# A change to a kernel

A Trainium2 kernel in Tile for eight cores. Each change is traced through the code before it is run; then its result is given, and at the end why.

## The inputs

From the reference program:

~~~python
kernel_name = 'mk_seq_postln_d1_jaxref_r8_f0c93c'
~~~

The reference program's inputs, by name, type and shape, before any split over the cores:

~~~text
L0_attn_x: bfloat16 [8, 512, 256]
L0_attn_Wq: bfloat16 [16, 256, 16]
L0_attn_bq: bfloat16 [16, 16]
L0_attn_Wk: bfloat16 [16, 256, 16]
L0_attn_bk: bfloat16 [16, 16]
L0_attn_Wv: bfloat16 [16, 256, 16]
L0_attn_bv: bfloat16 [16, 16]
L0_attn_Wo: bfloat16 [256, 256]
L0_attn_bo: bfloat16 [256]
L0_ffn_gate_w: bfloat16 [256, 768]
L0_ffn_up_w: bfloat16 [256, 768]
L0_ffn_down_w: bfloat16 [768, 256]
L0_ffn_gate_scale: bfloat16 [768]
L0_ffn_up_scale: bfloat16 [768]
L0_ffn_down_scale: bfloat16 [256]
~~~

## The kernel

This version passes the check below. Lines that stand in the diff are not repeated here, as marked.

~~~python
from concourse import mybir
import concourse.bass as bass
from concourse.masks import make_identity
F32 = mybir.dt.float32
BF = mybir.dt.bfloat16
I32 = mybir.dt.int32
U16 = mybir.dt.uint16
ALU = mybir.AluOpType
ACT = mybir.ActivationFunctionType
# ... lines 10 to 15 stand in the diff
        "L0_attn_x": (ALL, None, None),
        "L0_ffn_gate_w": ("hbm", ("core_a", "core_b")),
        "L0_ffn_up_w": ("hbm", ("core_a", "core_b")),
        "L0_ffn_down_w": (None, ALL),
        "L0_ffn_gate_scale": (("core_a", "core_b"),),
        "L0_ffn_up_scale": (("core_a", "core_b"),),
        "L0_ffn_down_scale": (ALL,),
# ... lines 23 to 44 stand in the diff
        freed_by = {}
        for n, o in ops.items():
# ... lines 47 to 55 stand in the diff
            for d in o["deps"]:
                if d not in end:
                    return None
                t = max(t, end[d] + (self.HOP if o["eng"] != "none" else 0))
            need = {}
            for tag, key in o["acq"]:
                i = len(allocs[tag]) + need.get(tag, 0) - self.caps[tag]
                need[tag] = need.get(tag, 0) + 1
                if i >= 0:
                    if i >= len(allocs[tag]):
                        return None
                    for f in freed_by[allocs[tag][i]]:
                        if f not in end:
                            return None
                        t = max(t, end[f] + self.HOP)
            return t
        todo = list(ops)
        while todo:
            cand = {}
            for n in todo:
                t = earliest(n)
                if t is not None:
                    cand.setdefault(ops[n]["eng"], []).append((t, n))
            assert cand, [n for n in todo][:12]
            eng = min(cand, key=lambda e: min(cand[e])[0])
            t0 = min(cand[eng])[0]
            best = max(
                (c for c in cand[eng] if c[0] <= t0 + 0.1),
                key=lambda c: prio[c[1]] + ops[c[1]]["bias"] - 2.0 * (c[0] - t0)
                + (0.3 if ops[c[1]]["mode"] == mode.get(eng) else 0.0),
# ... lines 86 to 103 stand in the diff
    with (
# ... lines 105 to 123 stand in the diff
        return ps_s.tile([128, 2, 512], F32, name=name, tag="s")
    def gtile(shape, dt, name):
        return ps_g.tile(shape, dt, name=name, tag="g")
    ident = cp.tile([128, 128], BF, name="ident")
    make_identity(nc, ident[:])
    pidx = cp.tile([128, 1], I32, name="pidx")
    nc.gpsimd.iota(pidx[:], [[0, 1]], base=0, channel_multiplier=1)
    xs = cp.tile([128, 4, 256], BF, name="xs")
    xin = ins["L0_attn_x"][0].rearrange("(b p) c -> p b c", p=128)
    wq, wk, wv = (cp.tile([128, 16, 2, 16], BF, name="w" + n) for n in "qkv")
    win = {n: ins["L0_attn_W" + n].rearrange("h (p j) d -> p h j d", j=2) for n in "qkv"}
    nc.sync.dma_start(out=xs[:, 0, :], in_=xin[:, 0, :])
    nc.scalar.dma_start(out=wq[:], in_=win["q"])
    nc.sync.dma_start(out=wk[:], in_=win["k"])
    nc.scalar.dma_start(out=xs[:, 1:4, :], in_=xin[:, 1:4, :])
    nc.sync.dma_start(out=wv[:], in_=win["v"])
    bqk = cp.tile([128, 2, 2], BF, name="bqk")
    for i, n in enumerate("qk"):
        nc.gpsimd.dma_start(
            out=bqk[:, i, :], in_=ins["L0_attn_b" + n].rearrange("(m h) d -> (h d) m", m=2)
        )
    mine = cp.tile([128, NW], BF, name="mine")
    nc.sync.dma_start(out=mine[:, 0:192], in_=ins["L0_ffn_gate_w"][:, :])
    nc.sync.dma_start(out=mine[:, 192:384], in_=ins["L0_ffn_up_w"][:, :])
    dw = ins["L0_ffn_down_w"].rearrange("(q r) o -> r q o", r=192)
    dm = mine[:, 384:576].rearrange("p (k o) -> p k o", k=6)
    nc.sync.dma_start(out=dm[:, 0:4, :], in_=dw[0:128])
    for e in range(2):
        nc.sync.dma_start(out=dm[64 * e : 64 * e + 64, 4:6, :], in_=dw[128:192, e::2, :])
    scl = cp.tile([128, NW], BF, name="scl")
    for n, lo, rep, w in (("gate", 0, 1, 192), ("up", 192, 1, 192), ("down", 384, 6, 32)):
        s = ins[f"L0_ffn_{n}_scale"]
        nc.sync.dma_start(
            out=scl[:, lo : lo + rep * w].rearrange("p (c i) -> p c i", c=rep),
            in_=s[:].unsqueeze(0).unsqueeze(0).broadcast_to([128, rep, w]),
        )
    bvo = cp.tile([128, 2, 256], BF, name="bvo")
    nc.gpsimd.dma_start(
        out=bvo[:, 0, :],
        in_=ins["L0_attn_bv"].rearrange("h d -> (h d)").unsqueeze(0).broadcast_to([128, 256]),
    )
    nc.gpsimd.dma_start(out=bvo[:, 1, :], in_=ins["L0_attn_bo"][:].unsqueeze(0).broadcast_to([128, 256]))
    wo = cp.tile([128, 2, 256], BF, name="wo")
    nc.sync.dma_start(out=wo[:], in_=ins["L0_attn_Wo"].rearrange("(k p) o -> p k o", p=128))
    junk = cp.tile([128, 256], BF, name="junk")
    nc.vector.memset(junk[:], 1.0)
    nhalf = cp.tile([128, 1], F32, name="nhalf")
    nc.vector.memset(nhalf[:], -0.5)
    vx = cp.tile([128, 4, 16, 17], BF, name="vx")
    nc.vector.memset(vx[:, :, :, 16:17], 1.0)
    pbit = cp.tile([128, 1], I32, name="pbit")
    nc.vector.tensor_single_scalar(pbit[:], pidx[:], 16, ALU.bitwise_and)
# ... lines 176 to 186 stand in the diff
    xT = cp.tile([128, 2, 512], BF, name="xT")
    wqj = cp.tile([128, 2, 16, 16], BF, name="wqj")
    wkj = cp.tile([128, 2, 16, 16], BF, name="wkj")
    qT = cp.tile([128, 2, 512], BF, name="qT")
    kT = cp.tile([128, 2, 2, 512], BF, name="kT")
    kb = cp.tile([128, 2, 2], F32, name="kb")
    xb = cp.tile([128, 4, 256], F32, name="xb")
    def f_kb():
        for e in range(2):
            nc.vector.tensor_scalar(kb[:, e, :], bqk[:, 1, :], hmask[:, e : e + 1], None, ALU.mult)
    add("kb", "DVE", 0.14, ["Lbqk"], f_kb)
    for j in range(2):
        add(f"wqj{j}", "DVE", 0.135, ["Lwq"], lambda j=j: nc.vector.tensor_copy(wqj[:, j], wq[:, :, j, :]))
        add(f"wkj{j}", "DVE", 0.135, ["Lwk"], lambda j=j: nc.vector.tensor_copy(wkj[:, j], wk[:, :, j, :]))
    def f_xt(b):
        tp = T["xt", b] = gtile([128, 2, 128], BF, "tpx")
        for j in range(2):
            nc.tensor.transpose(tp[:, j, :], xs[:, b, j::2], ident[:])
# ... lines 205 to 211 stand in the diff
                    p[:, m, :], lhsT=w[:, j, 8 * m : 8 * m + 8, :], rhs=xT[:, j, b * 128 : b * 128 + 128],
                    start=(j == 0), stop=(j == 1),
# ... lines 214 to 220 stand in the diff
        kp = T["kp", b]
        if e == 1 and b < 2:
            for m in range(2):
                nc.scalar.activation(
                    kT[:, e, m, b * 128 : b * 128 + 128], kp[:, m, :], ACT.Identity,
                    bias=kb[:, e, m : m + 1], scale=hmask[:, e : e + 1],
# ... lines 227 to 233 stand in the diff
        p = T["vp", b] = gtile([128, 256], F32, "vp")
        for j in range(2):
            nc.tensor.matmul(
                p[:], lhsT=xT[:, j, b * 128 : b * 128 + 128], rhs=wv[:, :, j, :],
                start=(j == 0), stop=(j == 1),
            )
    def f_ve(b):
        nc.vector.tensor_tensor(
            vx[:, b, :, 0:16], T["vp", b][:].rearrange("p (h d) -> p h d", d=16),
            bvo[:, 0, :].rearrange("p (h d) -> p h d", d=16), ALU.add,
# ... lines 244 to 263 stand in the diff
    wov = cp.tile([128, NW], BF, name="wov")
    wsc = cp.tile([128, NW], BF, name="wsc")
    wf = cp.tile([128, 8, NW], BF, name="wf")
    wc = cp.tile([128, 2, 2, 2, 128], BF, name="wc")
    magf = mag[:].bitcast(BF)
    add("z0", "DVE", 0.22, ["Lmine"], lambda: nc.vector.tensor_single_scalar(
        mag[:], mine[:].bitcast(U16), 0x7F80, ALU.bitwise_and))
    add("z1", "DVE", 0.22, ["z0"], lambda: nc.vector.tensor_scalar(
        mag[:], mag[:], float(0x3C80), float(0x0A40), ALU.max, ALU.add))
    add("z2", "DVE", 0.66, ["z1"], lambda: nc.vector.tensor_tensor(wr[:], mine[:], magf, ALU.add))
    add("z3", "DVE", 0.66, ["z2"], lambda: nc.vector.tensor_tensor(w8[:], wr[:], magf, ALU.subtract))
    add("z4", "DVE", 0.2, ["z3"], lambda: nc.vector.tensor_scalar(
        wov[:], w8[:], OVF, 1.0 / OVF, ALU.mult, ALU.mult))
    add("z5", "DVE", 0.35, ["z4", "Lscl"], lambda: nc.vector.tensor_tensor(wsc[:], wov[:], scl[:], ALU.mult))
    def gather(dst, src):
        with tc.collective(replica_groups=group, shared_outs=[dst], sems=1) as cc:
            (recv,) = cc.sems
            inc = cc.remote_dma_broadcast_einops(dst, src, remote_sem=recv, repeat="R p f -> S p R f")
            cc.wait_inc(recv, inc, acquire=[dst])
    add("zg", "Pool", 0.4, ["z5"], lambda: gather(wf[:], wsc[:]))
    add("zw", "none", 4.6, ["zg"])
    def f_wc(v):
        for j in range(2):
            lo = 192 * v + 128
            nc.vector.tensor_copy(
                wc[:, v, :, j, :].rearrange("p c (e i) -> p c e i", e=2),
                wf[:, 4 * j : 4 * j + 4, lo : lo + 64].rearrange("p (e c) i -> p c e i", c=2),
            )
    for v in range(2):
        add(f"wc{v}", "DVE", 0.4, ["zw"], lambda v=v: f_wc(v))
    def wgu(v, k, c):
        if k < 4:
            return wf[:, 2 * k + c, 192 * v : 192 * v + 128]
        return wc[:, v, c, k - 4, :]
    rl = cp.tile([128, 4, 16], F32, name="rl")
    pairs = []
    pairs.append((0, [[[0, 1, 8, 9], [2, 3, 10, 11]], [[4, 5, 12, 13], [6, 7, 14, 15]]]))
    for m in range(2):
        pairs.append((1, [[[8 * m + 4 * g, 8 * m + 4 * g + 1], [8 * m + 4 * g + 2, 8 * m + 4 * g + 3]]
                          for g in range(2)]))
    for tb in (2, 3):
        for m in range(2):
            for e in range(2):
                pairs.append((tb, [[[8 * m + 4 * g + e], [8 * m + 4 * g + 2 + e]] for g in range(2)]))
    def hp(tb):
        return 4 >> tb if tb < 2 else 1
# ... lines 310 to 328 stand in the diff
        nc.scalar.activation(p[:], T["s", pi, k], ACT.Exp, scale=0.25)
    def f_m(pi, k):
        tb = pairs[pi][0]
        diag = T["p", pi, k][:, :, :, tb * 128 : tb * 128 + 128]
        nc.gpsimd.affine_select(
            diag, diag, [[0, 2], [0, hp(tb)], [1, 128]], ALU.is_ge, 0.0, base=0, channel_multiplier=-1
        )
    def f_pv(pi, k):
        tb, units = pairs[pi]
        p = T["p", pi, k]
        first = ("o", tb) not in T
        if first:
            T["o", tb] = ps_o.tile([128, 16, 17], F32, name="o", tag="o")
        o = T["o", tb]
        for b in range(2):
            for hi in range(hp(tb)):
                h = units[k][b][hi]
                for sb in range(tb + 1):
                    nc.tensor.matmul(
                        o[:, h, :], lhsT=p[:, b, hi, sb * 128 : sb * 128 + 128],
                        rhs=vx[:, sb, h, :], start=first, stop=(sb == tb), skip_group_check=True,
                    )
                    first = False
    pvs = {tb: [] for tb in range(4)}
    last_exp = None
    for pi, (tb, units) in enumerate(pairs):
        hpb, w = hp(tb), (tb + 1) * 128
        nmm = 4 * hpb * (tb + 1)
# ... lines 357 to 370 stand in the diff
    def norm(n, tb, src, freed, dst, res, deps):
        key = (n, tb)
        def f_r():
            r = wp.tile([128, 256], F32, name="r", bufs=3)
# ... lines 375 to 380 stand in the diff
            mv = T[key, "mv"] = wp.tile([128, 2], F32, name="mv", bufs=4)
            nc.vector.bn_aggr(mv[:], T[key, "bs"][:])
            nc.vector.tensor_single_scalar(mv[:, 1:2], mv[:, 1:2], EPS, ALU.add)
        def f_rs():
            rs = T[key, "rs"] = wp.tile([128, 1], F32, name="rs", bufs=4)
            nc.gpsimd.tensor_tensor(rs[:], T[key, "mv"][:, 1:2], nhalf[:], ALU.pow)
        def f_n():
            t = T[dst, tb] = wp.tile([128, 256], BF, name=dst, bufs=3)
# ... lines 389 to 399 stand in the diff
            s = T[src, tb]
            for k in range(2):
# ... lines 402 to 410 stand in the diff
        y = wp.tile([128, 256], BF, name="y")
        nc.vector.tensor_tensor(
            y[:].rearrange("p (h d) -> p h d", d=16), T["o", tb][:, :, 0:16],
# ... lines 414 to 425 stand in the diff
                    nc.tensor.matmul(
                        s[:, v, j * 128 : j * 128 + 128], lhsT=wgu(v, 2 * i + j, c),
                        rhs=T["x1T", tb][:, c, :], start=(c == 0), stop=(c == 1),
# ... lines 429 to 435 stand in the diff
            sg[:], T["th", tb, i][:], 1.0, T["gu", tb, i][:, 0, :], ALU.add, ALU.mult
# ... lines 437 to 453 stand in the diff
        gather(oa[:], T["ot", tb][:])
    def f_st(tb):
# ... lines 456 to 486 stand in the diff
~~~

## The check

Each version is built for the chip and then run in the instruction-level simulator with its race detector on. The run must end, and the outputs must be finite and agree with the reference within bounds. A version can fail by a data race, a semaphore race, a deadlock, NaN or inf, wrong values, a read of memory that it has not written, or a refusal by the build. The simulator fills memory that was never written with NaN and refuses most reads of bytes that still belong to an earlier tile. Tile gives a tile its slot at its first write; tiles of one tag take their slots in the order in which the code first writes them, while other ready work may be reordered; a deadlock over slots is found when the kernel is built.

## Change 1, to the kernel above

~~~diff
--- before.py
+++ after.py
@@ -10,6 +10,44 @@
 ALL = ("core_a", "core_b", "hbm")
 EPS = 1e-5
 NW = 576
+RES_PE, SILU, ACT_FLIP = (3,), (2, 3), (3,)
+BIAS = {
+    "qe2": -9.3, "d00": -7.9, "d01": -5.4, "d02": 1.4, "s31": 27.1, "d30": 23.7, "d31": 22.4, "d32": 37.2,
+    "h20": 9.7, "h21": 13.8, "h22": 17.3, "sg11": 16.8, "nv2": -7.3, "e41": -3.8, "x11": 11.5, "s50": -24.0,
+    "d21": 17.1, "x1T1": 3.2, "e31": -8.4, "wv2": 3.1, "h30": 2.7, "nb1": 16.7, "wo1": -16.4, "silu": -26.1,
+    "th30": -7.5, "th31": -19.3, "th32": -36.3, "ke20": -12.2, "ke21": 9.4, "v71": -0.6, "wp3": -10.0, "s20": -2.9,
+    "m61": -12.2, "xc1": 31.9, "m90": 20.5, "vp0": 20.9, "d10": 4.8, "d11": -5.4, "d12": -3.4, "s00": 18.9,
+    "s01": 14.1, "e30": -7.0, "v91": 19.9, "e100": -12.6, "m20": 2.9, "m21": -15.3, "qp3": -6.4, "wkj0": -3.6,
+    "v00": 5.2, "wc1": -20.2, "v61": -5.9, "th20": 3.7, "ot3": 1.3, "nv0": 6.6, "qe0": 10.1, "wp2": 11.7,
+    "e61": -6.7, "kp3": -10.3, "v70": -10.2, "y1": 7.6, "h12": 9.4, "v20": 8.0, "v21": -6.7, "ve3": 5.9, "z5": -9.0,
+    "xb2": -8.5, "kp1": 10.7, "wr0": 18.5, "v40": 5.4, "v41": -1.8, "ag1": -6.6, "ty2": 17.7, "wb0": -19.2,
+    "ke31": 3.1, "m71": -29.3, "h11": 1.8, "xt0": 6.7, "e60": -5.2, "e50": 10.8, "e51": 11.9, "wo3": 1.5, "ag2": 3.8,
+    "ve2": -4.2, "nv3": -3.7, "wb2": -8.5, "s21": 9.2, "m30": 18.3, "m31": -5.0, "kb": 3.7, "th00": -1.5,
+    "th01": 17.5, "th02": 6.4, "wr2": -6.5, "wp0": 11.4, "th21": 15.4, "st2": -9.8, "th11": -5.7, "wv1": -16.2,
+    "ty0": -8.5, "gu31": 26.7, "np0": 10.6, "s41": 7.4, "m50": -9.1, "m51": -11.6, "sg12": -12.8, "s30": -9.1,
+    "z4": 7.3, "e81": 16.0, "vp2": -10.9, "m10": 18.4, "m11": 0.1, "m100": 11.0, "m101": -3.7, "wr1": 23.4,
+    "x13": -8.5, "z2": -9.9, "gu30": 28.7, "gu32": 16.6, "ve1": -11.1, "s11": 3.7, "v01": 17.3, "wkj1": 14.4,
+    "m80": -12.5, "m81": -8.6, "e20": 0.8, "wqj1": 0.9, "st3": 1.9, "e90": -13.6, "e70": -0.3, "h31": -3.4,
+    "x1T0": -19.0, "wb1": 2.6, "wo0": 2.2, "m60": -2.7, "e71": 8.4, "rl0": 14.9, "qp1": -16.3, "e10": -21.9,
+    "nr2": 8.9, "m40": -17.3, "ty1": 8.1, "s51": -3.7, "ot0": -15.0, "rl3": 7.0, "s10": -7.0, "s100": -6.8,
+    "s101": -1.4, "xb0": 2.3, "gu10": 5.8, "gu11": 4.2, "gu12": 2.4, "d20": 9.8, "d22": 11.0, "s80": 8.8,
+    "s81": -4.3, "wp1": 4.9, "e80": 14.0, "x10": 19.1, "x12": -7.3, "x1T2": -2.3, "x1T3": 11.5, "s70": 0.2,
+    "s71": 26.1, "s60": -9.3, "s61": 7.3, "e21": 4.5, "z0": -6.6, "y3": 21.8, "st0": 1.8, "e00": -15.2, "nr1": -20.9,
+    "ke10": -9.9, "ag3": 13.9, "e11": -16.9, "v90": -3.2, "y0": 5.1, "yT0": 12.6, "yT1": 18.2, "y2": 2.9, "yT2": 9.2,
+    "yT3": 11.9, "e91": -10.9, "s90": 22.3, "th12": 16.5, "wv3": 6.7, "tx11": -15.9, "rl2": -18.3, "sg01": 2.9,
+    "sg02": 24.8, "xc2": 0.7, "v10": 26.0, "v11": 27.5, "v100": 30.3, "v101": 32.5, "h00": 2.4, "h01": -0.1,
+    "h02": 7.1, "qe3": -3.5, "m00": -4.4, "m01": -5.3, "v51": 5.8, "gu01": 6.2, "e101": 4.3, "sg00": 21.4,
+    "kp0": 3.5, "m41": -4.9, "xc3": -23.3, "sg10": -8.9, "tx10": -1.7, "qp2": -11.5, "ke00": -11.3, "ke01": 4.2,
+    "np2": -3.2, "ve0": 4.2, "ke30": 13.5, "e40": 6.0, "th22": 15.3, "nb2": -1.4, "v30": 3.8, "v31": 8.0,
+    "nb0": -10.4, "xt2": -3.9, "wo2": 37.4, "ot2": -2.3, "gu20": -16.9, "e01": -3.1, "v50": -13.5, "ag0": 5.8,
+    "qp0": 8.8, "rl1": 8.8, "gu00": 0.8, "v81": -16.3, "wqj0": 6.9, "m70": -22.8, "nv1": 7.2, "s40": -1.4,
+    "h32": -0.2, "s91": 2.1, "v80": -6.4, "nb3": 5.2, "ot1": -9.9, "qe1": 5.9, "np3": 17.8, "gu02": 12.8,
+    "th10": 3.1, "vp3": 4.8, "st1": 11.9, "wv0": -0.8, "xc0": 1.8, "tx12": -17.3, "tx13": -16.7, "zg": -3.2,
+    "z1": 12.6, "wb3": -0.8, "m91": 27.4, "vp1": -0.2, "z3": -23.5, "nr0": 6.0, "ke11": -1.2, "xt3": -4.8,
+    "wx3": -2.2, "np1": -12.1, "v60": -12.8, "kp2": -0.3, "gu21": -2.4, "wc0": -11.7, "gu22": -4.0, "xb1": -0.8,
+    "xt1": -0.6, "h10": 6.3,
+}
+PE0, FILL = 9.3, (9.0, 22.0)
 OVF = 1.1 * 2.0**119
 def input_shard_spec():
     return {
@@ -23,22 +61,31 @@
     }
 class Plan:
     HOP = 0.12
+    TICK = 3.413
+    SLOW, FAST, BUSY = 1200.0, 1950.0, 3100.0
     def __init__(self, caps):
         self.caps = caps
         self.ops = {}
-    def add(self, name, eng, dur, deps, fn=None, acq=(), frees=(), mode=None, at=0.0, bias=0.0):
+        self.filler = None
+        self.joined = set()
+    def add(self, name, eng, dur, deps, fn=None, acq=(), frees=(), mode=None, at=0.0, bias=0.0, join=None):
         assert name not in self.ops, name
-        self.ops[name] = dict(eng=eng, dur=dur, deps=list(deps), fn=fn, acq=acq, frees=frees, mode=mode, at=at, bias=bias)
-    def order(self):
+        self.ops[name] = dict(
+            eng=eng, dur=dur, deps=list(deps), fn=fn, acq=list(acq), frees=frees, mode=mode, at=at, bias=bias, join=join
+        )
+    def order(self, t_begin, fill_from, fill_to):
         ops = self.ops
         users = {n: [] for n in ops}
         for n, o in ops.items():
             for d in o["deps"]:
                 users[d].append(n)
         prio = {}
+        def guess(o):
+            d = o["dur"]
+            return d[0] / 1600 + d[2] if isinstance(d, tuple) else d
         def rank(n):
             if n not in prio:
-                prio[n] = ops[n]["dur"] + max([rank(u) + self.HOP for u in users[n]], default=0.0)
+                prio[n] = guess(ops[n]) + max([rank(u) + self.HOP for u in users[n]], default=0.0)
             return prio[n]
         for n in ops:
             rank(n)
@@ -47,9 +94,20 @@
             for key in o["frees"]:
                 freed_by.setdefault(key, []).append(n)
         end, start, seq = {}, {}, []
-        free = {}
+        free = {"PE": t_begin}
         mode = {}
         allocs = {t: [] for t in self.caps}
+        work = {}
+        def pe_run(t, cols, weighted):
+            while cols > 1e-6:
+                k = int(t / self.TICK)
+                f = self.FAST if work.get(k - 1, 0.0) >= self.BUSY else self.SLOW
+                n = min(cols, ((k + 1) * self.TICK - t) * f + 1e-3)
+                work[k] = work.get(k, 0.0) + weighted * n / cols
+                weighted -= weighted * n / cols
+                t += n / f
+                cols -= n
+            return t
         def earliest(n):
             o = ops[n]
             t = max(free.get(o["eng"], 0.0), o["at"])
@@ -86,18 +144,61 @@
             )
             t, n = best
             o = ops[n]
-            dur = o["dur"]
-            if o["mode"] and mode.get(eng) not in (None, o["mode"]):
-                dur += 0.1
-            if o["mode"]:
-                mode[eng] = o["mode"]
+            both = None
+            if o["join"]:
+                both = o["join"]
+                todo.remove(n)
+                end[n] = 0.0
+                for tag, key in o["acq"]:
+                    allocs[tag].append(key)
+                t2 = earliest(both)
+                for tag, key in o["acq"]:
+                    allocs[tag].remove(key)
+                todo.append(n)
+                del end[n]
+                if t2 is None or t2 > t + 0.2:
+                    both = None
+                else:
+                    t = max(t, t2)
+                    self.joined.add(n)
+            if eng == "PE":
+                gap = t - free["PE"] - (0.1 if mode.get("PE") == "q" else 0.0) - 0.06
+                if gap > 0.1 and fill_from <= free["PE"] and t <= fill_to:
+                    t1 = free["PE"]
+                    k = 0
+                    while t1 < t - 0.16:
+                        t1 = pe_run(t1, 128, 128)
+                        k += 1
+                    if k:
+                        seq.append(k)
+                        mode["PE"] = "f"
+                        t = max(t, t1)
+                t1 = t + (0.1 if mode.get("PE") not in (None, o["mode"]) else 0.0)
+                mode["PE"] = o["mode"]
+                cols, weighted, fixed = o["dur"]
+                if both:
+                    weighted *= 2
+                if cols:
+                    t1 = pe_run(t1, cols, weighted) + fixed
+                else:
+                    k = int(t1 / self.TICK)
+                    work[k] = work.get(k, 0.0) + weighted
+                    t1 += fixed
+            else:
+                t1 = t + o["dur"]
             for tag, key in o["acq"]:
                 allocs[tag].append(key)
-            start[n], end[n] = t, t + dur
-            free[eng] = max(free.get(eng, 0.0), t + dur) if eng != "none" else 0.0
+            start[n], end[n] = t, t1
+            if eng != "none":
+                free[eng] = max(free.get(eng, 0.0), t1)
             seq.append(n)
             todo.remove(n)
-        self.start, self.end = start, end
+            if both:
+                for tag, key in ops[both]["acq"]:
+                    allocs[tag].append(key)
+                start[both], end[both] = t, t1
+                todo.remove(both)
+        self.start, self.end, self.work = start, end, work
         return seq
 def kernel(tc, ins, outs):
     nc = tc.nc
@@ -105,19 +206,20 @@
         tc.sbuf_pool(name="const", bufs=1) as cp,
         tc.sbuf_pool(name="work", bufs=2) as wp,
         tc.sbuf_pool(name="probs", bufs=8) as pp,
-        tc.psum_pool(name="ps_s", bufs=2) as ps_s,
+        tc.psum_pool(name="ps_s", bufs=3) as ps_s,
         tc.psum_pool(name="ps_o", bufs=1) as ps_o,
-        tc.psum_pool(name="ps_g", bufs=3) as ps_g,
+        tc.psum_pool(name="ps_g", bufs=1) as ps_g,
         tc.manual_schedule(),
     ):
         plan = body(tc, nc, ins, outs[0], cp, wp, pp, ps_s, ps_o, ps_g)
-        for name in plan.order():
-            fn = plan.ops[name]["fn"]
-            if fn:
-                fn()
+        for name in plan.order(PE0, FILL[0], FILL[1]):
+            if isinstance(name, int):
+                plan.filler(name)
+            elif plan.ops[name]["fn"]:
+                plan.ops[name]["fn"]()
 def body(tc, nc, ins, out, cp, wp, pp, ps_s, ps_o, ps_g):
     group = [list(range(8))]
-    plan = Plan({"s": 2, "g": 3, "o": 1, "p": 8})
+    plan = Plan({"s": 3, "g": 1, "o": 1, "p": 8})
     add = plan.add
     T = {}
     def slot(name):
@@ -176,11 +278,11 @@
     hmask = cp.tile([128, 2], F32, name="hmask")
     nc.vector.tensor_scalar(hmask[:, 0:1], pbit[:], -1.0 / 16, 1.0, ALU.mult, ALU.add)
     nc.vector.tensor_scalar(hmask[:, 1:2], pbit[:], 1.0 / 16, None, ALU.mult)
-    def warm(n):
-        w = ps_o.tile([128, 256], F32, name="warm", tag="o")
+    def filler(n):
+        w = ps_o.tile([128, 128], F32, name="warm", tag="o")
         for _ in range(n):
-            nc.tensor.matmul(w[:], lhsT=junk[:, 0:128], rhs=junk[:], start=True, stop=True)
-    warm(8)
+            nc.tensor.matmul(w[:], lhsT=junk[:, 0:128], rhs=junk[:, 0:128], start=True, stop=True)
+    plan.filler = filler
     for n, t in (("x0", 11.0), ("wq", 11.9), ("wk", 12.8), ("bqk", 12.6), ("x1", 13.4), ("wv", 14.3),
                  ("mine", 15.4), ("scl", 17.0), ("bvo", 15.5), ("wo", 17.6)):
         add("L" + n, "none", 0.0, [], at=t)
@@ -205,7 +307,9 @@
     def f_xc(b):
         (nc.scalar.copy if b % 2 else nc.vector.tensor_copy)(xT[:, :, b * 128 : b * 128 + 128], T["xt", b][:])
     def f_qp(b, w, name):
-        p = T[name, b] = gtile([128, 2, 128], F32, name)
+        if name == "qp":
+            T["pr", b] = slot("pr")
+        p = T[name, b] = T["pr", b][:, int(name == "kp"), 0:256].rearrange("p (m t) -> p m t", m=2)
         for m in range(2):
             for j in range(2):
                 nc.tensor.matmul(
@@ -214,7 +318,7 @@
                 )
     def f_qe(b):
         nc.vector.tensor_tensor(
-            qT[:, :, b * 128 : b * 128 + 128], T["qp", b][:],
+            qT[:, :, b * 128 : b * 128 + 128], T["qp", b],
             bqk[:, 0, :].unsqueeze(2).broadcast_to([128, 2, 128]), ALU.add,
         )
     def f_ke(b, e):
@@ -227,7 +331,7 @@
                 )
         else:
             nc.vector.scalar_tensor_tensor(
-                kT[:, e, :, b * 128 : b * 128 + 128], kp[:], hmask[:, e : e + 1],
+                kT[:, e, :, b * 128 : b * 128 + 128], kp, hmask[:, e : e + 1],
                 kb[:, e, :].unsqueeze(2).broadcast_to([128, 2, 128]), ALU.mult, ALU.add,
             )
     def f_vp(b):
@@ -244,20 +348,20 @@
         )
     for b in range(4):
         lx = "Lx0" if b == 0 else "Lx1"
-        add(f"xt{b}", "PE", 0.22, [lx], lambda b=b: f_xt(b), acq=[("g", f"xt{b}")], mode="f")
+        add(f"xt{b}", "PE", (256, 256, 0.03), [lx], lambda b=b: f_xt(b), acq=[("g", f"xt{b}")], mode="f")
         add(f"xc{b}", "ACT" if b % 2 else "DVE", 0.26 if b % 2 else 0.2, [f"xt{b}"], lambda b=b: f_xc(b), frees=[f"xt{b}"])
-        add(f"qp{b}", "PE", 0.43, [f"xc{b}", "wqj0", "wqj1"], lambda b=b: f_qp(b, wqj, "qp"),
-            acq=[("g", f"qp{b}")], mode="f")
-        add(f"qe{b}", "DVE", 0.335, [f"qp{b}", "Lbqk"], lambda b=b: f_qe(b), frees=[f"qp{b}"])
-        add(f"kp{b}", "PE", 0.43, [f"xc{b}", "wkj0", "wkj1"], lambda b=b: f_qp(b, wkj, "kp"),
-            acq=[("g", f"kp{b}")], mode="f")
+        add(f"qp{b}", "PE", (512, 512, 0.03), [f"xc{b}", "wqj0", "wqj1"], lambda b=b: f_qp(b, wqj, "qp"),
+            acq=[("s", f"qk{b}")], mode="f")
+        add(f"qe{b}", "DVE", 0.335, [f"qp{b}", "Lbqk"], lambda b=b: f_qe(b), frees=[f"qk{b}"])
+        add(f"kp{b}", "PE", (512, 512, 0.03), [f"xc{b}", f"qp{b}", "wkj0", "wkj1"], lambda b=b: f_qp(b, wkj, "kp"), mode="f")
         for e in range(2):
-            add(f"ke{b}{e}", "ACT" if e and b < 2 else "DVE", 0.4, [f"kp{b}", "kb"],
-                lambda b=b, e=e: f_ke(b, e), frees=[f"kp{b}"])
-        add(f"vp{b}", "PE", 0.43, [f"xc{b}", "Lwv"], lambda b=b: f_vp(b), acq=[("g", f"vp{b}")], mode="f")
+            add(f"ke{b}{e}", "ACT" if e and b < 2 else "DVE", 0.4, [f"kp{b}", "kb"] + ([f"ke{b}0"] if e else []),
+                lambda b=b, e=e: f_ke(b, e), frees=[f"qk{b}"])
+        add(f"vp{b}", "PE", (512, 512, 0.03), [f"xc{b}", "Lwv"], lambda b=b: f_vp(b), acq=[("g", f"vp{b}")], mode="f")
         add(f"ve{b}", "DVE", 0.335, [f"vp{b}", "Lbvo"], lambda b=b: f_ve(b), frees=[f"vp{b}"])
-        add(f"xb{b}", "Pool", 0.55, [lx, "Lbvo"], lambda b=b: nc.gpsimd.tensor_tensor(
-            xb[:, b, :], xs[:, b, :], bvo[:, 1, :], ALU.add))
+        if b not in RES_PE:
+            add(f"xb{b}", "Pool", 0.55, [lx, "Lbvo"], lambda b=b: nc.gpsimd.tensor_tensor(
+                xb[:, b, :], xs[:, b, :], bvo[:, 1, :], ALU.add))
     mag = cp.tile([128, NW], U16, name="mag")
     wr = cp.tile([128, NW], F32, name="wr")
     w8 = cp.tile([128, NW], BF, name="w8")
@@ -310,19 +414,21 @@
     def f_s(pi, k):
         tb, units = pairs[pi]
         hpb, w = hp(tb), (tb + 1) * 128
-        view = slot("s")[:, :, 0 : hpb * w].rearrange("p b (h w) -> p b h w", h=hpb)
-        T["s", pi, k] = view
+        ks = [k, 1] if (k == 0 and f"s{pi}0" in plan.joined) else [k]
+        for k in ks:
+            T["s", pi, k] = slot("s")[:, :, 0 : hpb * w].rearrange("p b (h w) -> p b h w", h=hpb)
         for hi in range(hpb):
             for sb in range(tb + 1):
-                for b in range(2):
-                    h = units[k][b][hi]
-                    m, g, e = h // 8, (h % 8) // 2, h % 2
-                    nc.tensor.matmul(
-                        view[:, b, hi, sb * 128 : sb * 128 + 128],
-                        lhsT=kT[32 * g : 32 * g + 32, e, m, sb * 128 : sb * 128 + 128],
-                        rhs=qT[32 * g : 32 * g + 32, m, tb * 128 : tb * 128 + 128],
-                        start=True, stop=True,
-                    )
+                for k in ks:
+                    for b in range(2):
+                        h = units[k][b][hi]
+                        m, g, e = h // 8, (h % 8) // 2, h % 2
+                        nc.tensor.matmul(
+                            T["s", pi, k][:, b, hi, sb * 128 : sb * 128 + 128],
+                            lhsT=kT[32 * g : 32 * g + 32, e, m, sb * 128 : sb * 128 + 128],
+                            rhs=qT[32 * g : 32 * g + 32, m, tb * 128 : tb * 128 + 128],
+                            start=True, stop=True,
+                        )
     def f_e(pi, k):
         tb = pairs[pi][0]
         p = T["p", pi, k] = pp.tile([128, 2, hp(tb), (tb + 1) * 128], BF, name="p", tag="p")
@@ -357,14 +463,14 @@
         deps = [f"qe{tb}"] + [f"ke{b}{e}" for b in range(tb + 1) for e in range(2)]
         for k in range(2):
             prev = [f"s{pi}0"] if k else [f"s{pi - 1}1"] if pi else []
-            add(f"s{pi}{k}", "PE", nmm * 0.1 / 4 + 0.05, deps + prev, lambda pi=pi, k=k: f_s(pi, k),
-                acq=[("s", f"s{pi}{k}")], mode="q", bias=8.0)
+            add(f"s{pi}{k}", "PE", (nmm * 32, nmm * 16, 0.04), deps + prev, lambda pi=pi, k=k: f_s(pi, k),
+                acq=[("s", f"s{pi}{k}")], mode="q", join=None if k else f"s{pi}1")
             add(f"e{pi}{k}", "ACT", 0.05 + 2 * hpb * w / 1200, [f"s{pi}{k}"] + ([last_exp] if last_exp else []),
-                lambda pi=pi, k=k: f_e(pi, k), acq=[("p", f"p{pi}{k}")], frees=[f"s{pi}{k}"], bias=8.0)
+                lambda pi=pi, k=k: f_e(pi, k), acq=[("p", f"p{pi}{k}")], frees=[f"s{pi}{k}"])
             last_exp = f"e{pi}{k}"
             add(f"m{pi}{k}", "Pool", 0.1 + 2 * hpb * 128 / 1100, [f"e{pi}{k}"], lambda pi=pi, k=k: f_m(pi, k))
             first = not pvs[tb]
-            add(f"v{pi}{k}", "PE", 0.027 * 2 * hpb * (tb + 1), [f"m{pi}{k}"] + [f"ve{b}" for b in range(tb + 1)]
+            add(f"v{pi}{k}", "PE", (0, 34 * hpb * (tb + 1), 0.027 * 2 * hpb * (tb + 1)), [f"m{pi}{k}"] + [f"ve{b}" for b in range(tb + 1)]
                 + (pvs[tb][-1:] or (pvs[tb - 1][-1:] if tb else [])), lambda pi=pi, k=k: f_pv(pi, k),
                 acq=[("o", f"o{tb}")] if first else (), frees=[f"p{pi}{k}"], mode="f")
             pvs[tb].append(f"v{pi}{k}")
@@ -375,6 +481,8 @@
             nc.vector.tensor_tensor(r[:], T[src, tb], res(), ALU.add)
             T[key, "r"] = r[:]
         def f_bs():
+            if tb in RES_PE:
+                T[key, "r"] = T[src, tb]
             bs = T[key, "bs"] = wp.tile([128, 6], F32, name="bs", bufs=4)
             nc.vector.bn_stats(bs[:], T[key, "r"])
         def f_mv():
@@ -389,11 +497,13 @@
             nc.vector.tensor_scalar(
                 t[:], T[key, "r"], T[key, "mv"][:, 0:1], T[key, "rs"][:], ALU.subtract, ALU.mult
             )
-        add(f"{n}r{tb}", "DVE", 0.335, deps, f_r, frees=[freed])
-        add(f"{n}b{tb}", "DVE", 0.335, [f"{n}r{tb}"], f_bs)
+        if tb not in RES_PE:
+            add(f"{n}r{tb}", "DVE", 0.335, deps, f_r, frees=[freed])
+            deps, freed = [f"{n}r{tb}"], None
+        add(f"{n}b{tb}", "DVE", 0.335, deps, f_bs)
         add(f"{n}v{tb}", "DVE", 0.27, [f"{n}b{tb}"], f_mv)
         add(f"{n}p{tb}", "Pool", 0.6, [f"{n}v{tb}"], f_rs)
-        add(f"{dst}{tb}", "DVE", 0.323, [f"{n}p{tb}"], f_n)
+        add(f"{dst}{tb}", "DVE", 0.323, [f"{n}p{tb}"], f_n, frees=[freed] if freed else ())
     def flip(src, dst, tb, dep):
         def f_t():
             tp = T["tp" + src, tb] = gtile([128, 2, 128], BF, "tp")
@@ -402,9 +512,9 @@
                 nc.tensor.transpose(tp[:, k, :], s[:, k * 128 : k * 128 + 128], ident[:])
         def f_c():
             t = T[dst, tb] = wp.tile([128, 2, 128], BF, name=dst)
-            nc.vector.tensor_copy(t[:], T["tp" + src, tb][:])
-        add(f"t{src}{tb}", "PE", 0.22, [dep], f_t, acq=[("g", f"t{src}{tb}")], mode="f")
-        add(f"{dst}{tb}", "DVE", 0.2, [f"t{src}{tb}"], f_c, frees=[f"t{src}{tb}"])
+            (nc.scalar.copy if tb in ACT_FLIP else nc.vector.tensor_copy)(t[:], T["tp" + src, tb][:])
+        add(f"t{src}{tb}", "PE", (256, 256, 0.03), [dep], f_t, acq=[("g", f"t{src}{tb}")], mode="f")
+        add(f"{dst}{tb}", "ACT" if tb in ACT_FLIP else "DVE", 0.25 if tb in ACT_FLIP else 0.2, [f"t{src}{tb}"], f_c, frees=[f"t{src}{tb}"])
     def f_rl(tb):
         nc.vector.reciprocal(rl[:, tb, :], T["o", tb][:, :, 16])
     def f_y(tb):
@@ -414,12 +524,23 @@
             rl[:, tb, :].unsqueeze(2).broadcast_to([128, 16, 16]), ALU.mult,
         )
         T["y", tb] = y
+    def f_wx(tb):
+        r = T["rp", tb] = slot("rp")[:, 0, 0:256]
+        nc.tensor.matmul(r, lhsT=ident[:], rhs=xs[:, tb, :], start=True, stop=False, skip_group_check=True)
+        nc.tensor.matmul(
+            r, lhsT=junk[0:1, 0:128], rhs=bvo[0:1, 1, :], start=False, stop=False, skip_group_check=True
+        )
     def f_wo(tb):
-        r = T["rp", tb] = gtile([128, 256], F32, "rp")[:]
+        pre = tb in RES_PE
+        if not pre:
+            T["rp", tb] = gtile([128, 256], F32, "rp")[:]
         for k in range(2):
-            nc.tensor.matmul(r, lhsT=T["yT", tb][:, k, :], rhs=wo[:, k, :], start=(k == 0), stop=(k == 1))
+            nc.tensor.matmul(
+                T["rp", tb], lhsT=T["yT", tb][:, k, :], rhs=wo[:, k, :], start=(k == 0 and not pre), stop=(k == 1),
+                skip_group_check=True,
+            )
     def f_gu(tb, i):
-        s = T["gu", tb, i] = gtile([128, 2, 256], F32, "gu")
+        s = T["gu", tb, i] = slot("gu")[:, :, 0:256]
         for v in range(2):
             for j in range(2):
                 for c in range(2):
@@ -429,7 +550,10 @@
                     )
     def f_th(tb, i):
         th = T["th", tb, i] = wp.tile([128, 256], F32, name="th", bufs=3)
-        nc.scalar.activation(th[:], T["gu", tb, i][:, 0, :], ACT.Tanh, scale=0.5)
+        if tb in SILU:
+            nc.scalar.activation(th[:], T["gu", tb, i][:, 0, :], ACT.Silu)
+        else:
+            nc.scalar.activation(th[:], T["gu", tb, i][:, 0, :], ACT.Tanh, scale=0.5)
     def f_sg(tb, i):
         sg = T["sg", tb, i] = wp.tile([128, 256], F32, name="sg")
         nc.vector.scalar_tensor_tensor(
@@ -437,17 +561,27 @@
         )
     def f_h(tb, i):
         h = T["h", tb, i] = wp.tile([128, 256], BF, name="h", bufs=6)
+        if tb in SILU:
+            nc.vector.tensor_tensor(h[:], T["th", tb, i][:], T["gu", tb, i][:, 1, :], ALU.mult)
+            return
         nc.vector.scalar_tensor_tensor(
             h[:], T["sg", tb, i][:], 0.5, T["gu", tb, i][:, 1, :], ALU.mult, ALU.mult
         )
     def f_d(tb, i):
         if i == 0:
-            T["r2", tb] = slot("r2")[:, 0, 0:256] if tb == 3 else gtile([128, 256], F32, "r2")[:]
+            if tb in RES_PE:
+                T["r2", tb] = slot("r2")[:, 0, 0:256]
+                nc.tensor.matmul(
+                    T["r2", tb], lhsT=ident[:], rhs=T["x1", tb][:], start=True, stop=False, skip_group_check=True
+                )
+            else:
+                T["r2", tb] = gtile([128, 256], F32, "r2")[:]
         for j in range(2):
             k = 2 * i + j
             nc.tensor.matmul(
                 T["r2", tb], lhsT=T["h", tb, i][:, j * 128 : j * 128 + 128],
-                rhs=wf[:, :, 384 + 32 * k : 384 + 32 * k + 32], start=(k == 0), stop=(k == 5),
+                rhs=wf[:, :, 384 + 32 * k : 384 + 32 * k + 32], start=(k == 0 and tb not in RES_PE),
+                stop=(k == 5), skip_group_check=True,
             )
     def f_out(tb):
         oa = T["oa", tb] = wp.tile([128, 8, 256], BF, name="oa")
@@ -456,31 +590,40 @@
         nc.sync.dma_start(
             out=out[:, tb * 128 : tb * 128 + 128, :].rearrange("r p c -> p r c"), in_=T["oa", tb][:]
         )
+    tanhs = []
+    def f_silu():
+        t = wp.tile([128, 1], F32, name="dummy")
+        nc.scalar.activation(t[:], nhalf[:], ACT.Silu)
     for tb in range(4):
         add(f"rl{tb}", "DVE", 0.165, pvs[tb][-1:], lambda tb=tb: f_rl(tb))
         add(f"y{tb}", "DVE", 0.335, [f"rl{tb}"], lambda tb=tb: f_y(tb), frees=[f"o{tb}"])
         flip("y", "yT", tb, f"y{tb}")
-        add(f"wo{tb}", "PE", 0.43, [f"yT{tb}", "Lwo"], lambda tb=tb: f_wo(tb), acq=[("g", f"rp{tb}")], mode="f")
-        norm("n", tb, "rp", f"rp{tb}", "x1", lambda tb=tb: xb[:, tb, :], [f"wo{tb}", f"xb{tb}"])
+        pre = tb in RES_PE
+        if pre:
+            add(f"wx{tb}", "PE", (512, 258, 0.03), [f"v{len(pairs) - 2}0", "e101"], lambda tb=tb: f_wx(tb), acq=[("s", f"rp{tb}")], mode="f")
+        add(f"wo{tb}", "PE", (512, 512, 0.03), [f"yT{tb}", "Lwo"] + ([f"wx{tb}"] if pre else []), lambda tb=tb: f_wo(tb),
+            acq=[] if pre else [("g", f"rp{tb}")], mode="f")
+        norm("n", tb, "rp", f"rp{tb}", "x1", lambda tb=tb: xb[:, tb, :], [f"wo{tb}"] + ([] if pre else [f"xb{tb}"]))
         flip("x1", "x1T", tb, f"x1{tb}")
         for i in range(3):
             hk = f"{tb}{i}"
-            add(f"gu{hk}", "PE", 0.86, [f"x1T{tb}", "zw"] + (["wc0", "wc1"] if i == 2 else []),
-                lambda tb=tb, i=i: f_gu(tb, i), acq=[("g", f"gu{hk}")], mode="f")
-            add(f"th{hk}", "ACT", 0.264, [f"gu{hk}"], lambda tb=tb, i=i: f_th(tb, i))
-            add(f"sg{hk}", "DVE", 0.335, [f"th{hk}"], lambda tb=tb, i=i: f_sg(tb, i))
-            add(f"h{hk}", "DVE", 0.335, [f"sg{hk}"], lambda tb=tb, i=i: f_h(tb, i), frees=[f"gu{hk}"])
-            add(f"d{hk}", "PE", 0.43, ([f"h{tb}{j}" for j in range(3)] if tb < 3 else [f"h{hk}"]) + ([f"d{tb}{i - 1}"] if i else []),
-                lambda tb=tb, i=i: f_d(tb, i), acq=() if i else [("s" if tb == 3 else "g", f"r2{tb}")], mode="f")
+            add(f"gu{hk}", "PE", (1024, 1024, 0.03), [f"x1T{tb}", "zw"] + (["wc0", "wc1"] if i == 2 else []),
+                lambda tb=tb, i=i: f_gu(tb, i), acq=[("s", f"gu{hk}")], mode="f")
+            silu = tb in SILU
+            add(f"th{hk}", "ACT", 0.264, [f"gu{hk}"] + (["silu"] if silu else []), lambda tb=tb, i=i: f_th(tb, i))
+            if not silu:
+                add(f"sg{hk}", "DVE", 0.335, [f"th{hk}"], lambda tb=tb, i=i: f_sg(tb, i))
+                tanhs.append(f"th{hk}")
+            add(f"h{hk}", "DVE", 0.335, [f"th{hk}" if silu else f"sg{hk}"], lambda tb=tb, i=i: f_h(tb, i), frees=[f"gu{hk}"])
+            add(f"d{hk}", "PE", (512, 512, 0.03), ([f"h{tb}{j}" for j in range(3)] if tb not in RES_PE else [f"h{hk}"]) + ([f"d{tb}{i - 1}"] if i else []),
+                lambda tb=tb, i=i: f_d(tb, i), acq=() if i else [("s" if tb in RES_PE else "g", f"r2{tb}")], mode="f")
+        if tb == min(SILU):
+            add("silu", "ACT", 1.4, ["e101"] + tanhs, f_silu)
         norm("w", tb, "r2", f"r2{tb}", "ot", lambda tb=tb: T["x1", tb][:], [f"d{tb}2"])
         add(f"ag{tb}", "Pool", 0.2, [f"ot{tb}"], lambda tb=tb: f_out(tb))
         add(f"aw{tb}", "none", 2.8, [f"ag{tb}"])
         add(f"st{tb}", "SP", 0.4, [f"aw{tb}"], lambda tb=tb: f_st(tb))
         add(f"sw{tb}", "none", 3.3, [f"st{tb}"])
-    for tb in range(4):
-        for n in ("rl", "y", "ty", "yT", "wo", "nr", "nb", "nv", "np", "x1", "tx1", "x1T", "wr", "wb", "wv", "wp", "ot", "ag"):
-            plan.ops[f"{n}{tb}"]["bias"] = 3.0 * (3 - tb)
-        for n in ("gu", "th", "sg", "h", "d"):
-            for i in range(3):
-                plan.ops[f"{n}{tb}{i}"]["bias"] = 3.0 * (3 - tb)
+    for name, bias in BIAS.items():
+        plan.ops[name]["bias"] = bias
     return plan
~~~

### Trace

1. Hunks in order.
- Constants: `RES_PE=(3,)`, `SILU=(2,3)`, `ACT_FLIP=(3,)`, `BIAS`, `PE0`, `FILL`.
- `Plan`: a PE clock model, `join`, and integer filler entries in `seq`.
- Pools: `ps_s` 2 to 3, `ps_g` 3 to 1; plan caps `s` 3, `g` 1.
- `warm(8)` becomes `filler(n)` on tag "o".
- q and k projections move from "g" to one "s" tile; `f_s` may emit two units.
- Block 3's residuals go through PE (`f_wx`, identity in `f_d`); norms read PSUM directly.
- `gu` moves to "s"; blocks 2 and 3 use Silu; block 3's flips copy on ACT.
- The bias loop is replaced by the table.

2. PSUM space. An "s" tile `[128, 2, 512]` F32 is 4096 bytes, two banks, so three take 6. The "o" tile is 16*17*4 = 1088 bytes, one bank; "g" holds at most `[128,256]` F32, 1024 bytes, one bank. The sum is 6+1+1 = 8 of 8 banks. It fits with none spare.

3. Projections. `slot("pr")` is created when `name == "qp"`; `kp` has `qp{b}` among its deps, so `T["pr", b]` exists. `int(name == "kp")` puts q in bank 0 and k in bank 1. Within a bank, m=0 runs j=0,1 to its end before m=1 starts, so the second `start` clears only finished groups. `qk{b}` is freed by `qe`, `ke{b}0` and `ke{b}1`, all three readers. Both views are already APs, and the uses drop `[:]`; `kp[:, m, :]` in the ACT branch still indexes an AP. Shapes are `[128, 2, 128]`. Closed.

4. Joined scores. With `s{pi}1` joined, `ks = [0, 1]` and two slots are taken in the order in which `allocs` records them. For pi=0, hi=0 the heads are 0, 2, 4, 6, so row groups 0, 1, 2, 3 write four different banks. The next hi has heads 1, 3, 5, 7, again groups 0 to 3, each in its own bank. At pi=1 (m=0) units give heads 0,2 and 4,6; for pi=3 the same. Do two row tiles ever meet in one bank? No: g is fixed per (k, b) in every pair. The Trainium skill's page on PSUM warns about different row tiles in one bank, and this layout keeps them apart. The joined op is removed from `todo` and never put in `seq`, so it is not emitted twice; `e{pi}1` finds `T["s", pi, 1]`.

5. Block 3's first residual. `f_wx` starts bank 0 of an "s" slot with `ident.T @ xs[:, 3, :]`, then adds a K=1 product of `junk[0:1]` (1.0, memset) and `bvo[0:1, 1, :]`, which is bo. `f_wo` uses `start=(k == 0 and not pre)`, False, so it accumulates on set bits. The result is x + bo + yWo, what `xb` gave. `wo3` depends on `wx3`. `xb3` is gone; its only reader `nr3` is gone too, and neither stands in `BIAS`. `x13` frees `rp3` after the last read by `f_n`; `f_bs` sets `T[key, "r"]` first. VectorE takes one PSUM tensor there plus pointer scalars from SBUF: legal.

6. Second residual. `f_d(3, 0)` starts with `ident` times bf16 `x1`, and later products have start False. `r23` is freed by `ot3`. Blocks 0 to 2 keep `start=(k == 0)`. Values are equal in substance.

7. Silu. Tanh path: 0.5*g*(1+tanh(g/2))*u. New: silu(g)*u. These are equal, and `f_h` reads one SBUF and one PSUM tensor. The `dummy` tile is written from `nhalf`. `sg2x` and `sg3x` are absent from both plan and `BIAS`; `min(SILU)` is 2, by which time `tanhs` holds blocks 0 and 1.

8. Slot cycles in "s". gu2x waits for `silu`, which waits for all six tanhs of blocks 0 and 1 and `e101`. Could three gu2 tiles fill "s" first? The planner makes an op a candidate only when the freeing ops of the slot are already ordered, and otherwise asserts. If it finishes, emission order carries every free before the reuse. With `g` at 1, no op holds "g" while a consumer needs another "g" (transpose to copy, `vp` to `ve`, `wo` to `nr`, `d` to `wr`), so that tag cannot stick by itself.

9. The filler. `filler` takes `ps_o.tile([128, 128], F32, name="warm", tag="o")`, one slot, but `order` adds nothing to `allocs["o"]`. Can a filler fall between `v00` and `v01`, while `o` of block 0 is live? Then `warm` would wait for `y0`, which waits for `v01`, behind `warm` on PE: a deadlock. The guard is only `fill_from <= free["PE"] and t <= fill_to`, to 22.0. Rough times: `xt0` 11.0, `qp0` near 12.3, `kp0` 13.2, `ke00` to 14.0, `ke01` to 14.5, `s00` near 14.6, `e00` to 16.0, `m00` (1.03) to 17.1, `v00` about 17.3. `m01` ends near 18.2, and `v01` follows. So block 0's tile can be live inside the window.

10. Does a gap above 0.16 (0.26 after mode "q") occur there? Competing PE work at 17 to 22 is `vp`, `xt`, `qp`, `kp` of blocks 1 to 3 and later scores, several microseconds in all, but limited by three "s" slots and one "g". A filler directly before `v10` is harmless, since `y0` is already emitted when `v10` becomes a candidate; one after `v01` waits for `y0`, which may not be emitted yet and can then stand on VectorE behind an op that waits for PE work behind the filler. Dangerous places are gaps between `v00` and `v01`, between `v01` and the emission of `y0`, and between `v10`, `v11`, `v20`, `v21`. The biases (`v10` 26.0, `v11` 27.5, `v01` 17.3) pull the products of a block together but do not exclude a gap. Hand arithmetic does not settle this, so it stays an open risk.

11. SBUF rings in `wp`. `x1` has 3 buffers, `y` and `yT` 2, and the planner models none of them. Would `x13` be ordered before `wr0`? Block 3 needs `e101`, late in the plan, while block 0's chain is ready far earlier; the same holds for `h` with 6 buffers and `oa` with 2. A cycle would need a very odd order, and the table gives none visibly.

12. Bias keys. `plan.ops[name]` raises on a missing name; `wx3`, `silu`, `x13`, `ag3`, `e101` all exist, and the `sg` entries cover only blocks 0 and 1. The table matches this exact structure, which points to tuning on it.

13. Weighing. Dataflow, banks, accumulation flags and operand rules close. The riskiest new access is the `warm` write on tag "o" before 22.0; no printed guard closes it, only the density of PE work does. If it fails, the build finds a slot deadlock first. The forecast leans narrowly to a pass.

Verdict before the run: it passes the check (chance of passing: 57 in 100).

### Result

The version deadlocked.

~~~text
concourse.bass_interp.DeadlockException: Deadlock detected!
Tile sg_828 (needed by I-829, InstTensorScalarPtr from kernel.py::559) is waiting for a slot of tag 'sg' (without tag= or offset=, a tile's tag is its name) of pool 'work' (bufs=2); all of that tag's slots are held by sg_803, sg_815.
Tile gu_852 (needed by I-853, InstMatmult from kernel.py::547) is waiting for a slot of tag 's' of pool 'ps_s' (bufs=3); all of that tag's slots are held by gu_761, gu_778, gu_789.
If the tiles on a line above must be live at the same time, raise bufs= for their tag or give some of them another tag.
Core 0, ins I-839, InstTensorScalarPtr from kernel.py::567 deadlocked waiting for instruction I-829, InstTensorScalarPtr from kernel.py::559 to start in instruction I-839
Core 0, ins I-849, InstTensorScalarPtr from kernel.py::567 deadlocked waiting for instruction I-839, InstTensorScalarPtr from kernel.py::567 to start in instruction I-849
Core 0, ins I-851, InstTensorScalarPtr from kernel.py::567 deadlocked waiting for instruction I-829, InstTensorScalarPtr from kernel.py::559 to complete in instruction I-851
Core 0, ins I-851, InstTensorScalarPtr from kernel.py::567 deadlocked waiting for instruction I-849, InstTensorScalarPtr from kernel.py::567 to start in instruction I-851
Core 0, ins I-854, InstMatmult from kernel.py::547 deadlocked waiting for instruction I-853, InstMatmult from kernel.py::547 to start in instruction I-854
Core 0, ins I-855, InstMatmult from kernel.py::547 deadlocked waiting for instruction I-854, InstMatmult from kernel.py::547 to start in instruction I-855
Core 0, ins I-857, InstMatmult from kernel.py::547 deadlocked waiting for instruction I-
~~~

## Trying a fix

The message: sg_828, written by I-829, needs one of tag 'sg''s two slots; sg_803 and sg_815 hold both. Their releasing readers, the `f_h` instructions, stand behind I-829 on VectorE: I-839 waits for I-829 to start, I-849 for I-839, and I-851 for both I-849 and I-829's result. PE waits in turn: gu_852 needs a gu slot that an `h` frees. The last line is cut. `Plan` models s, g, o and p, not the rings of `wp`. Three live gu tiles allow three sg writes before the first h; the new `BIAS` table (`sg02` 24.8 against `h00` 2.4) permits that order. `sg` must supply three. Reordering would undo the tuning. Other unmodelled compute rings share the slip: y, yT, x1T, x1, ot, h, r, bs, mv, rs.

~~~diff
--- before.py
+++ after.py
@@ -478,5 +478,5 @@
         key = (n, tb)
         def f_r():
-            r = wp.tile([128, 256], F32, name="r", bufs=3)
+            r = wp.tile([128, 256], F32, name="r", bufs=6)
             nc.vector.tensor_tensor(r[:], T[src, tb], res(), ALU.add)
             T[key, "r"] = r[:]
@@ -484,15 +484,15 @@
             if tb in RES_PE:
                 T[key, "r"] = T[src, tb]
-            bs = T[key, "bs"] = wp.tile([128, 6], F32, name="bs", bufs=4)
+            bs = T[key, "bs"] = wp.tile([128, 6], F32, name="bs", bufs=8)
             nc.vector.bn_stats(bs[:], T[key, "r"])
         def f_mv():
-            mv = T[key, "mv"] = wp.tile([128, 2], F32, name="mv", bufs=4)
+            mv = T[key, "mv"] = wp.tile([128, 2], F32, name="mv", bufs=8)
             nc.vector.bn_aggr(mv[:], T[key, "bs"][:])
             nc.vector.tensor_single_scalar(mv[:, 1:2], mv[:, 1:2], EPS, ALU.add)
         def f_rs():
-            rs = T[key, "rs"] = wp.tile([128, 1], F32, name="rs", bufs=4)
+            rs = T[key, "rs"] = wp.tile([128, 1], F32, name="rs", bufs=8)
             nc.gpsimd.tensor_tensor(rs[:], T[key, "mv"][:, 1:2], nhalf[:], ALU.pow)
         def f_n():
-            t = T[dst, tb] = wp.tile([128, 256], BF, name=dst, bufs=3)
+            t = T[dst, tb] = wp.tile([128, 256], BF, name=dst, bufs=4)
             nc.vector.tensor_scalar(
                 t[:], T[key, "r"], T[key, "mv"][:, 0:1], T[key, "rs"][:], ALU.subtract, ALU.mult
@@ -512,5 +512,5 @@
                 nc.tensor.transpose(tp[:, k, :], s[:, k * 128 : k * 128 + 128], ident[:])
         def f_c():
-            t = T[dst, tb] = wp.tile([128, 2, 128], BF, name=dst)
+            t = T[dst, tb] = wp.tile([128, 2, 128], BF, name=dst, bufs=4)
             (nc.scalar.copy if tb in ACT_FLIP else nc.vector.tensor_copy)(t[:], T["tp" + src, tb][:])
         add(f"t{src}{tb}", "PE", (256, 256, 0.03), [dep], f_t, acq=[("g", f"t{src}{tb}")], mode="f")
@@ -519,5 +519,5 @@
         nc.vector.reciprocal(rl[:, tb, :], T["o", tb][:, :, 16])
     def f_y(tb):
-        y = wp.tile([128, 256], BF, name="y")
+        y = wp.tile([128, 256], BF, name="y", bufs=4)
         nc.vector.tensor_tensor(
             y[:].rearrange("p (h d) -> p h d", d=16), T["o", tb][:, :, 0:16],
@@ -556,10 +556,10 @@
             nc.scalar.activation(th[:], T["gu", tb, i][:, 0, :], ACT.Tanh, scale=0.5)
     def f_sg(tb, i):
-        sg = T["sg", tb, i] = wp.tile([128, 256], F32, name="sg")
+        sg = T["sg", tb, i] = wp.tile([128, 256], F32, name="sg", bufs=3)
         nc.vector.scalar_tensor_tensor(
             sg[:], T["th", tb, i][:], 1.0, T["gu", tb, i][:, 0, :], ALU.add, ALU.mult
         )
     def f_h(tb, i):
-        h = T["h", tb, i] = wp.tile([128, 256], BF, name="h", bufs=6)
+        h = T["h", tb, i] = wp.tile([128, 256], BF, name="h", bufs=12)
         if tb in SILU:
             nc.vector.tensor_tensor(h[:], T["th", tb, i][:], T["gu", tb, i][:, 1, :], ALU.mult)
~~~

At most three gu tiles are live in the plan and each `h` frees one, so three sg slots suffice, as three th slots do. The other enlarged rings hold one slot per tile ever written, so none is reused. The added space is near 11 KiB per partition, small against SBUF, and PSUM is unchanged. PE had reached gu_852, so the early fillers likely cleared tag "o". What remains is a wrong value or race that the deadlock hid. Chance of passing: 88 in 100.

The patched version passed the check.

The run confirms that the deadlock is gone and hides no second one; the patched version was not run on a chip. The patch cures the fault. It gives up about 11 KiB of SBUF per partition, and no part of the change. Only the `sg` ring answers the message: no run tested the other eight raised counts alone, so their need is not proven. Biases that order each `h` before a third `sg` are another place to mend.

## Why change 1 failed

The rule comes from the code and the message: `Plan` accounts only for the tags in `{"s": 3, "g": 1, "o": 1, "p": 8}`, so it may emit an order that another tag's ring cannot hold. The earlier passing kernel also had two `sg` slots and room for three `gu` tiles. Likely its order protected it: equal biases within a block, and `gu` modelled at 0.86 against 0.335 for `sg` and `h`.

On a chip. The build stops while the instructions are being ordered, so no program exists and nothing reaches a chip.

The trace in hindsight. Step 11 went wrong. It states that the planner models none of the `wp` rings, then lists `x1`, `y`, `yT`, `h` and `oa` and omits `sg`, the tag that stuck. It closes with "A cycle would need a very odd order, and the table gives none visibly", which was never tested.

Three printed facts pointed there: `sg` inherits `bufs=2`; `gu` may hold three "s" slots; and `BIAS` ranks `"sg00": 21.4` and `"sg02": 24.8` far above `"h00": 2.4` and `"h01": -0.1`, where the old loop gave both kinds one bias per block. Among ready ops within 0.1 of each other, such biases can put `sg` ahead of `h`.

Step 8's "emission order carries every free before the reuse" holds only for modelled tags; the `sg` stall still blocked "s". Step 8 also misplaces a dependency: `silu` is among the deps of `th2x`, not of `gu2x`, so a `gu2x` can take an "s" slot before `silu` runs. The filler risk of steps 9 and 10 did not come true: the message's slot lines name tags 'sg' and 's', not 'o', and the patched version passed with the filler and its window unchanged.

To carry over. When a change retunes a hand-made schedule or lets more producers be live, list every pool tag that the planner does not count. For each, compare its `bufs` with how many tiles the new order can write before the first one's last reader. If there are more tiles than slots, the order deadlocks when all of that tag's slots are held and none of the holders' last readers can run until the waiting write has run, because each stands behind the write on one in-order engine or through a chain of waits over several.
